# A change to a kernel

A Trainium2 kernel in Tile for eight cores. Each change is traced through the code before it is run; then its result is given, and at the end why.

## The inputs

From the reference program:

~~~python
kernel_name = 'mk_xattn_seq_d1_seqx_r2_03d48e'
~~~

The reference program's inputs, by name, type and shape, before any split over the cores:

~~~text
x: bfloat16 [4, 1024, 1024]
ctx_2048: bfloat16 [4, 1601, 1024]
mask_Bx1xSxS2_ff0: bfloat16 [4, 1, 1024, 1601]
L0_xattn_Wq: bfloat16 [1024, 1024]
L0_xattn_bq: bfloat16 [1024]
L0_xattn_Wk: bfloat16 [1024, 256]
L0_xattn_bk: bfloat16 [256]
L0_xattn_Wv: bfloat16 [1024, 256]
L0_xattn_bv: bfloat16 [256]
L0_xattn_Wo: bfloat16 [1024, 1024]
L0_xattn_bo: bfloat16 [1024]
L0_xattn_gamma: bfloat16 [1024]
L0_xattn_beta: bfloat16 [1024]
~~~

## The kernel

This version passes the check below.

~~~python
from contextlib import ExitStack
from concourse import bass, mybir
from concourse.libnrt import PhysicalAddress, logical_to_physical_core_id
from concourse.kernels.custom_comms.mesh import tile_mesh_allgather_device
from concourse.masks import make_identity
from concourse.replica_groups import get_dma_mask_from_physical
F32 = mybir.dt.float32
BF16 = mybir.dt.bfloat16
AF = mybir.ActivationFunctionType
ALU = mybir.AluOpType
P = 128
S = 1601
NS = 13
H = 1024
LB = 4
EPS = 1e-6
NARMS = 128
PB = 22
PB2 = 17
SCALE = 32 ** -0.5
RZ_LO, RZ_HI = 1e-30, 1e20
MASK_OFF, MASK_LO, MASK_HI = -300.0, -60.0, 20.0
def input_shard_spec():
    return {
        "x": (("core_a", "core_b"), "hbm", None),
        "ctx_2048": (("core_a", "core_b"), None, None),
        "mask_Bx1xSxS2_ff0": (("core_a", "core_b"), None, "hbm", None),
    }
def rows(s):
    return min(P, S - s * P)
def kernel(tc, ins, outs):
    nc = tc.nc
    x = ins["x"][0]
    ctx = ins["ctx_2048"][0]
    mask = ins["mask_Bx1xSxS2_ff0"][0, 0]
    wq, wk, wv, wo = (ins["L0_xattn_W" + c] for c in "qkvo")
    bq, bk, bv, bo = (ins["L0_xattn_b" + c] for c in "qkvo")
    gamma, beta = ins["L0_xattn_gamma"], ins["L0_xattn_beta"]
    out = outs[0]
    outer = ExitStack()
    es = ExitStack()
    with outer:
        const = outer.enter_context(tc.sbuf_pool(name="const", bufs=1))
        late = outer.enter_context(ExitStack())
        ec = es.enter_context
        outer.push(es)
        two = ec(tc.sbuf_pool(name="two", bufs=2))
        four = ec(tc.sbuf_pool(name="four", bufs=4))
        pp = ec(tc.sbuf_pool(name="pp", bufs=PB))
        ps_s = ec(tc.psum_pool(name="ps_s", bufs=3))
        ps_m = ec(tc.psum_pool(name="ps_m", bufs=1))
        x_sb = const.tile([P, LB, H], BF16, name="x_sb")
        wqp = const.tile([P, 2, 8, 4, P], BF16, name="wqp")
        wk_sb = const.tile([P, 8, 256], BF16, name="wk_sb")
        wv_sb = const.tile([P, 8, 256], BF16, name="wv_sb")
        brow = const.tile([10, P], BF16, name="brow")
        bvb = const.tile([P, 256], BF16, name="bvb")
        ctxT = const.tile([P, 8, NS * P], BF16, name="ctxT")
        KT = const.tile([P, 2, NS * P], BF16, name="KT")
        V = const.tile([P, NS, 8, 34], BF16, name="V")
        biasc = const.tile([P, 10], F32, name="biasc")
        mhalf = const.tile([P, 1], F32, name="mhalf")
        epst = const.tile([P, 1], F32, name="epst")
        rzall = const.tile([P, LB, 32], F32, name="rzall")
        mok = const.tile([P, 2, LB, 2], F32, name="mok")
        mcnt = const.tile([P, 3, LB, 2], F32, name="mcnt")
        ones = const.tile([P, 1], BF16, name="ones")
        okm = const.tile([P, 2 * LB * 32 + 4 * LB], F32, name="okm")
        flags = const.tile([1, 8, 16], F32, name="flags")
        ident = const.tile([P, P], BF16, name="ident")
        blocks = [(0, P), (P, P), (2 * P, P), (3 * P, 64), (3 * P + 64, 64)]
        NB = len(blocks)
        recv = [nc.dram_tensor(f"recv{i}", [8, n, H], BF16) for i, (_, n) in enumerate(blocks)]
        cc = ec(tc.collective(replica_groups=[list(range(8))], shared_outs=[r[:] for r in recv] + [flags[:]], sems=NB + 7))
        ec(tc.manual_schedule())
        early = ExitStack()
        outer.push(early)
        pp2 = early.enter_context(tc.sbuf_pool(name="pp2", bufs=PB2, side="right"))
        ps2 = ExitStack()
        outer.push(ps2)
        ps_x = [ps2.enter_context(tc.psum_pool(name="ps_x", bufs=1))]
        x_r = x.rearrange("(b p) h -> p b h", p=P)
        wq_r = wq[:, :].rearrange("(k p) n -> p k n", p=P)
        wk_r = wk[:, :].rearrange("(k p) n -> p k n", p=P)
        wv_r = wv[:, :].rearrange("(k p) n -> p k n", p=P)
        wo_r = wo[:, :].rearrange("(k p) n -> p k n", p=P)
        ld = nc.sync.dma_start
        ctx_nat = {}
        mask_nat = {}
        wq_st = {}
        def load_ctx(s):
            t = pp2.tile([P, H], BF16, name="q")
            ctx_nat[s] = t
            n = rows(s)
            ld(out=t[:n, :], in_=ctx[s * P : s * P + n, :])
        def load_mask(lb):
            t = two.tile([P, S], BF16, name="maskn")
            mask_nat[lb] = t
            ld(out=t[:], in_=mask[lb * P : (lb + 1) * P, :])
        def load_x(lb):
            ld(out=x_sb[:, lb, :], in_=x_r[:, lb, :])
        def load_wq(c, i):
            t = pp2.tile([P, H], BF16, name="q")
            wq_st[c, i] = t
            ld(out=t[:].rearrange("p (k n) -> p k n", k=2), in_=wq_r[:, 2 * i : 2 * i + 2, c * 512 : c * 512 + 512])
        def perm_wq(c, k, op):
            op(wqp[:, c, k].rearrange("p g (j d) -> p g j d", j=4), wq_st[c, k // 2][:, (k % 2) * 512 : (k % 2) * 512 + 512].rearrange("p (j g d) -> p g j d", j=4, g=4))
        ld(out=brow[0:4, :].rearrange("g (j d) -> g j d", j=4), in_=bq[0:512].rearrange("(j g d) -> g j d", j=4, g=4))
        ld(out=brow[4:8, :].rearrange("g (j d) -> g j d", j=4), in_=bq[512:1024].rearrange("(j g d) -> g j d", j=4, g=4))
        ld(out=brow[8:10, :], in_=bk[:].rearrange("(c n) -> c n", c=2))
        load_ctx(0)
        ld(out=wk_sb[:], in_=wk_r)
        load_x(0)
        for i in range(4):
            load_wq(0, i)
        load_ctx(1)
        load_mask(0)
        load_ctx(2)
        load_ctx(3)
        load_ctx(4)
        ld(out=bvb[:], in_=bv[None, :].to_broadcast([P, 256]))
        ld(out=wv_sb[:], in_=wv_r)
        for s in range(5, 9):
            load_ctx(s)
        load_x(1)
        for i in range(4):
            load_wq(1, i)
        warm = pp.tile([P, 2, 512], BF16, name="p")[:, 0, :]
        nc.vector.memset(warm, 0.0)
        make_identity(nc, ident[:])
        nc.vector.memset(V[:, :, :, 32:33], 1.0)
        nc.vector.memset(mhalf[:], -0.5)
        nc.vector.memset(ones[:], 1.0)
        nc.vector.memset(epst[:], EPS)
        xT = {}
        QT = {}
        emT = {}
        onat = {}
        flip = [0]
        now = [-1]
        def misc(shape, dt):
            flip[0] ^= 1
            pool = ps_x[0] if ps_x and flip[0] else ps_m
            return pool.tile(shape, dt, name="m")
        def chunks(n, cost, fn):
            return [(cost, lambda i=i: fn(i)) for i in range(n)]
        def warmup(n):
            t = ps_s.tile([P, 2, 512], F32, name="s")
            for i in range(n):
                nc.tensor.matmul(t[:, i % 2, :], warm[:, 0:P], warm, start=True, stop=True)
        def bias_item():
            t = misc([P, 10], BF16)
            nc.tensor.transpose(t[:], brow[:], ident[:10, :10])
            nc.vector.tensor_copy(biasc[:], t[:])
        def xt_item(lb, op=nc.vector.tensor_copy):
            def f(i):
                t = misc([P, 8, P], BF16)
                for k in range(8):
                    nc.tensor.transpose(t[:, k, :], x_sb[:, lb, k * P : (k + 1) * P], ident[:])
                xT[lb] = four.tile([P, 8, P], BF16, name="xT")
                op(xT[lb][:], t[:])
            return chunks(1, 1024, f)
        def ct_item(s, op=nc.vector.tensor_copy):
            def f(i):
                n = rows(s)
                t = misc([P, 8, P], BF16)
                src = ctx_nat.pop(s)
                for k in range(8):
                    nc.tensor.transpose(t[:, k, :n], src[:n, k * P : (k + 1) * P], ident[:n, :n])
                op(ctxT[:, :, s * P : s * P + n], t[:, :, :n])
            return chunks(1, 1024, f)
        def q_item(lb, c):
            st = {}
            def f(i):
                if i == 0:
                    st["t"] = misc([P, 4, P], F32)
                t = st["t"]
                for k in (2 * i, 2 * i + 1):
                    for g in range(4):
                        nc.tensor.matmul(t[:, g, :], wqp[:, c, k, g, :], xT[lb][:, k, :], start=(g == 0 and k == 0), stop=(g == 3 and k == 7))
                if i == 3:
                    q = two.tile([P, 4, P], BF16, name="QT", bufs=3)
                    QT[lb, c] = q
                    nc.vector.tensor_tensor(q[:], t[:], biasc[:, 4 * c : 4 * c + 4, None].to_broadcast([P, 4, P]), ALU.add)
            return chunks(4, 1024, f)
        def qg_item(lb, c, g):
            def f(i):
                t = misc([P, P], F32)
                for k in range(8):
                    nc.tensor.matmul(t[:], wqp[:, c, k, g, :], xT[lb][:, k, :], start=k == 0, stop=k == 7)
                if g == 0:
                    QT[lb, c] = two.tile([P, 4, P], BF16, name="QT", bufs=3)
                nc.vector.tensor_scalar(QT[lb, c][:, g, :], t[:], biasc[:, 4 * c + g : 4 * c + g + 1], None, ALU.add)
            return chunks(1, 1024, f)
        def k_item(ss, c):
            st = {}
            def f(i):
                if i == 0:
                    st["t"] = misc([P, 4, P], F32)
                t = st["t"]
                s = ss[i]
                n = rows(s)
                for k in range(8):
                    nc.tensor.matmul(t[:, i, :n], wk_sb[:, k, c * P : (c + 1) * P], ctxT[:, k, s * P : s * P + n], start=(i == 0 and k == 0), stop=(i == len(ss) - 1 and k == 7))
                if i == len(ss) - 1:
                    w = sum(rows(a) for a in ss)
                    nc.vector.tensor_scalar(KT[:, c, ss[0] * P : ss[0] * P + w], t[:].rearrange("p a b -> p (a b)")[:, 0:w], biasc[:, 8 + c : 9 + c], None, ALU.add)
            return chunks(len(ss), 1024, f)
        v_done = {}
        def v_item(ss, c):
            st = {}
            def f(i):
                if i == 0:
                    st["t"] = misc([P, 4, P], F32)
                t = st["t"]
                s = ss[i]
                n = rows(s)
                for k in range(8):
                    nc.tensor.matmul(t[:n, i, :], ctxT[:, k, s * P : s * P + n], wv_sb[:, k, c * P : (c + 1) * P], start=(i == 0 and k == 0), stop=(i == len(ss) - 1 and k == 7))
                if i == len(ss) - 1:
                    m = len(ss)
                    nc.vector.tensor_tensor(
                        V[:n, ss[0] : ss[0] + m, 4 * c : 4 * c + 4, 0:32],
                        t[:n, 0:m, :].rearrange("p a (h d) -> p a h d", h=4),
                        bvb[:n, None, c * P : (c + 1) * P].to_broadcast([n, m, P]).rearrange("p a (h d) -> p a h d", h=4),
                        ALU.add,
                    )
                    v_done.update({(x, c): now[0] for x in ss})
            return chunks(len(ss), 1024, f)
        def m_item(lb, half):
            def f(i):
                if half == 0:
                    emT[lb] = four.tile([P, NS, P], BF16, name="emT")
                ss = list(range(0, 8)) if half == 0 else list(range(8, NS))
                t = misc([P, 8, P], BF16)
                for i, s in enumerate(ss):
                    n = rows(s)
                    nc.tensor.transpose(t[:n, i, :], mask_nat[lb][:, s * P : s * P + n], ident[:])
                if half == 0:
                    nc.scalar.activation(emT[lb][:, 0:8, :], t[:], AF.Exp)
                else:
                    nc.scalar.activation(emT[lb][:, 8:12, :], t[:, 0:4, :], AF.Exp)
                    nc.scalar.activation(emT[lb][:65, 12, :], t[:65, 4, :], AF.Exp)
            return chunks(1, 1024 if half == 0 else 640, f)
        def mask_range(lb, i):
            hf, kind = divmod(i, 3)
            m = mask_nat[lb][:, hf * 801 : min(S, hf * 801 + 801)]
            d = two.tile([P, 801], BF16, name="mscr", bufs=1)[:, 0 : min(801, S - hf * 801)]
            acc = mcnt[:, kind, lb, hf : hf + 1]
            if kind == 0:
                nc.vector.tensor_scalar(d, m, MASK_LO, 0.0, ALU.is_lt, ALU.add, accum_out=acc)
            elif kind == 1:
                nc.vector.tensor_scalar(d, m, MASK_OFF, 0.0, ALU.is_le, ALU.add, accum_out=acc)
            else:
                nc.vector.tensor_scalar(d, m, MASK_HI, 0.0, ALU.is_gt, ALU.add, accum_out=acc)
        def mask_ok():
            nc.vector.tensor_tensor(mok[:, 0], mcnt[:, 0], mcnt[:, 1], ALU.is_equal)
            nc.vector.tensor_scalar(mok[:, 1], mcnt[:, 2], 0.0, None, ALU.is_equal)
        phases = [(0, 0, 0, P), (1, 0, 0, P), (2, 0, 0, P), (3, 0, 0, P), (0, 1, 0, P), (1, 1, 0, P), (2, 1, 0, P), (3, 1, 0, 64), (3, 1, 64, 64)]
        steps = []
        for ph, (lb, c, l0, nl) in enumerate(phases):
            w = P // nl
            for s0 in range(0, NS, w):
                steps.append((ph, tuple(range(s0, min(NS, s0 + w)))))
        NT = len(steps)
        first = [min(t for t in range(NT) if steps[t][0] == ph) for ph in range(len(phases))]
        s_ps = {}
        p_sb = {}
        def scores(t):
            ph, ss = steps[t]
            lb, c, l0, nl = phases[ph]
            tl = [ps_s.tile([P, 2, 512], F32, name="s") for _ in range(2)]
            for i, s in enumerate(ss):
                n = rows(s)
                for j in range(4):
                    r = slice(32 * j, 32 * j + 32)
                    q = QT[lb, c][r, :, l0 : l0 + nl]
                    o = tl[j // 2][:n, j % 2, i * 4 * nl : (i + 1) * 4 * nl]
                    if nl == P:
                        q = q.rearrange("p g l -> p (g l)")
                    else:
                        o = o.rearrange("p (g l) -> p g l", g=4)
                    nc.tensor.matmul(o, KT[r, c, s * P : s * P + n], q, start=i == 0, stop=i == len(ss) - 1)
            s_ps[t] = tl
        def expo(t, h):
            ph, ss = steps[t]
            nl = phases[ph][3]
            n = rows(ss[0])
            w = len(ss) * 4 * nl
            pool = pp2 if (t < NS and h == 1) else pp
            p = pool.tile([P, 2, 512], BF16, name="q" if pool is pp2 else "p")
            p_sb[t, h] = p
            if w == 512:
                nc.scalar.activation(p[:n].rearrange("p a l -> p (a l)"), s_ps[t][h][:n].rearrange("p a l -> p (a l)"), AF.Exp, scale=SCALE)
            else:
                nc.scalar.activation(p[:n, :, 0:w], s_ps[t][h][:n, :, 0:w], AF.Exp, scale=SCALE)
        def on_pool(t, h):
            return h == 1 and t < NT - 8 and (t < 13 or t % 2 == 1)
        def mult(t, h):
            ph, ss = steps[t]
            lb, c, l0, nl = phases[ph]
            p = p_sb[t, h]
            eng = nc.gpsimd if on_pool(t, h) else nc.vector
            n = rows(ss[0])
            if nl == P:
                v = p[:n].rearrange("p a (g l) -> p (a g) l", l=P)
                eng.tensor_tensor(v, v, emT[lb][:n, ss[0], None, :].to_broadcast([n, 8, P]), ALU.mult)
            else:
                for i, s in enumerate(ss):
                    v = p[:n, :, i * 256 : i * 256 + 256].rearrange("p a (g l) -> p a g l", g=4)
                    eng.tensor_tensor(v, v, emT[lb][:n, s, None, None, l0 : l0 + nl].to_broadcast([n, 2, 4, nl]), ALU.mult)
        av_ps = {}
        av_done = {}
        def av_chunk(ph, h, t):
            lb, c, l0, nl = phases[ph]
            ss = steps[t][1]
            half = nl < P
            slot = (ph, 0) if half else (ph, h)
            opening = t == first[ph] and (h == 0 or not half)
            closing = ss[-1] == NS - 1 and (h == 1 or not half)
            if opening:
                av_ps[slot] = av_pool[0].tile([P, 8, 33], F32, name="m")
            a = av_ps[slot]
            p = p_sb.pop((t, h))
            pf = p[:].rearrange("p a l -> p (a l)")
            for si, s in enumerate(ss):
                n = rows(s)
                for i in range(4 if half else 8):
                    jj = i // 2 if half else i // 4
                    o = jj * 512 + si * 256 + (i % 2) * P if half else i * P
                    to = 4 * h + i if half else i
                    nc.tensor.matmul(
                        a[:, to, :],
                        pf[:n, o : o + P],
                        V[:n, s, 4 * c + 2 * h + jj, 0:33],
                        start=opening and si == 0 and i == 0,
                        stop=closing and si == len(ss) - 1 and i == (3 if half else 7),
                    )
            if closing:
                if half:
                    o = onat[lb, l0] = L["two"].tile([P, 8, 32], BF16, name="onh")[:]
                    rz = rzall[:, lb, 16 + l0 // 8 : 24 + l0 // 8, None]
                else:
                    if lb not in onat:
                        onat[lb] = four.tile([P, 32, 32], BF16, name="onat")
                    h0 = 16 * c + 8 * h
                    o = onat[lb][:, h0 : h0 + 8, :]
                    rz = rzall[:, lb, h0 : h0 + 8, None]
                nc.vector.reciprocal(rz, a[:, :, 32:33])
                nc.vector.tensor_tensor(o, a[:, :, 0:32], rz.to_broadcast([P, 8, 32]), ALU.mult)
                av_done[ph, 1 if half else h] = now[0]
        oT = {}
        yt = {}
        stt = {}
        L = {}
        def open_late():
            early.close()
            L["one"] = lp = late.enter_context(tc.sbuf_pool(name="late", bufs=1, side="right"))
            L["two"] = late.enter_context(tc.sbuf_pool(name="late2", bufs=2, side="right"))
            for nm, shape in (("wo", [P, 8, H]), ("bo", [P, H]), ("ga", [P, H]), ("be", [P, H])):
                L[nm] = lp.tile(shape, BF16, name="l_" + nm)
            ld(out=L["wo"][:], in_=wo_r)
            L["wop"] = lp.tile([P, 2, 2, H], BF16, name="l_wop")
            wo_p = wo[:, :].rearrange("(h jj gp g2 d) n -> h jj gp d g2 n", h=4, jj=2, gp=2, g2=2)
            for h in range(2):
                for jj in range(2):
                    for gp in range(2):
                        p0 = jj * 64 + gp * 32
                        ld(out=L["wop"][p0 : p0 + 32, h], in_=wo_p[2 + h, jj, gp])
            for nm, src in (("bo", bo), ("ga", gamma), ("be", beta)):
                ld(out=L[nm][:], in_=src[None, :].to_broadcast([P, H]))
        def ot_item(lb, k0, k1):
            def f(i):
                if lb not in oT:
                    oT[lb] = L["two"].tile([P, 8, P], BF16, name="oT")
                t = misc([P, 8, P], BF16)
                o = onat[lb][:].rearrange("p h d -> p (h d)")
                for k in range(k0, k1):
                    nc.tensor.transpose(t[:, k - k0, :], o[:, k * P : (k + 1) * P], ident[:])
                nc.vector.tensor_copy(oT[lb][:, k0:k1, :], t[:, 0 : k1 - k0, :])
            return chunks(1, 128 * (k1 - k0), f)
        def oth(key, t, op):
            oT[key] = L["two"].tile([P, 2, P], BF16, name="oTh")
            o = onat[key].rearrange("p h d -> p (h d)")
            for h in range(2):
                nc.tensor.transpose(t[:, h, :], o[:, h * P : (h + 1) * P], ident[:])
            op(oT[key][:], t[:, 0:2, :])
        def oth_item(key):
            return chunks(1, 256, lambda i: oth(key, misc([P, 8, P], BF16), nc.vector.tensor_copy))
        def oph_mm(o, key, h, hf, stop):
            for g2 in range(2):
                nc.tensor.matmul(o, oT[key][:, h, g2 * 64 : g2 * 64 + 64], L["wop"][:, h, g2, hf * 512 : hf * 512 + 512], start=False, stop=stop and g2 == 1)
        def xb_pre(lb):
            yt[lb] = two.tile([P, H], F32, name="yt", bufs=1)
            nc.gpsimd.tensor_tensor(yt[lb][:], x_sb[:, lb, :], L["bo"][:], ALU.add)
        def op_item(lb, hf):
            st = {}
            cs = slice(hf * 512, hf * 512 + 512)
            def f(i):
                if i == 0:
                    st["t"] = misc([P, 512], F32)
                t = st["t"]
                for k in (2 * i, 2 * i + 1):
                    nc.tensor.matmul(t[:], oT[lb][:, k, :], L["wo"][:, k, cs], start=k == 0, stop=k == 7)
                if i == 3:
                    if hf == 0:
                        stt[lb] = two.tile([P, 2, 6], F32, name="stt")
                    nc.vector.tensor_tensor(yt[lb][:, cs], t[:], yt[lb][:, cs], ALU.add)
                    nc.vector.bn_stats(stt[lb][:, hf, :], yt[lb][:, cs])
                    if hf == 1:
                        finish(lb, lb, P)
            return chunks(4, 1024, f)
        yc = {}
        def pre_item(hf):
            lb = LB - 1
            st = {}
            cs = slice(hf * 512, hf * 512 + 512)
            def f(i):
                if i == 0:
                    st["t"] = misc([P, 512], F32)
                t = st["t"]
                if i == 0:
                    nc.tensor.matmul(t[:], ident[:], x_sb[:, lb, cs], start=True, stop=False)
                    nc.tensor.matmul(t[:], ident[:], L["bo"][:, cs], start=False, stop=False)
                else:
                    for k in (2 * i - 2, 2 * i - 1):
                        nc.tensor.matmul(t[:], oT[lb][:, k, :], L["wo"][:, k, cs], start=False, stop=k == 3)
                if i == 2:
                    if hf == 0:
                        yc["hi"] = L["one"].tile([P, H], BF16, name="ychi")
                        yc["lo"] = L["one"].tile([P, H], BF16, name="yclo")
                    nc.vector.tensor_copy(yc["hi"][:, cs], t[:])
                    nc.vector.tensor_tensor(yc["lo"][:, cs], t[:], yc["hi"][:, cs], ALU.subtract)
            return chunks(3, 1024, f)
        def yc_add(o, l0, hf):
            cs = slice(hf * 512, hf * 512 + 512)
            nc.tensor.matmul(o, ident[:, l0 : l0 + 64], yc["hi"][:, cs], start=True, stop=False)
            nc.tensor.matmul(o, ident[:, l0 : l0 + 64], yc["lo"][:, cs], start=False, stop=False)
        def oph_item(l0, hf):
            key = (LB - 1, l0)
            st = {}
            cs = slice(hf * 512, hf * 512 + 512)
            def f(i):
                if i == 0:
                    st["t"] = misc([P, 512], F32)
                    yc_add(st["t"][:64], l0, hf)
                    return
                t = st["t"]
                oph_mm(t[:64], key, i - 1, hf, i == 2)
                if i == 2:
                    if hf == 0:
                        stt[key] = two.tile([P, 2, 6], F32, name="stt")
                        yt[key] = two.tile([P, H], F32, name="yt", bufs=1)
                    nc.vector.tensor_copy(yt[key][:64, cs], t[:64])
                    nc.vector.bn_stats(stt[key][:64, hf, :], yt[key][:64, cs])
                    if hf == 1:
                        finish(key, LB - 1, 64)
            return chunks(3, 1024, f)
        def moments(key, n):
            mv = two.tile([P, 2], F32, name="mv")
            nc.vector.bn_aggr(mv[:n], stt[key][:n].rearrange("p a b -> p (a b)"))
            ve = two.tile([P, 1], F32, name="ve")
            nc.vector.tensor_scalar(ve[:n], mv[:n, 1:2], EPS, None, ALU.add)
            rs = two.tile([P, 1], F32, name="rs")
            nc.gpsimd.tensor_tensor(rs[:n], ve[:n], mhalf[:n], ALU.pow)
            return mv, rs
        dveq = []
        def finish(key, blk, n):
            y = yt[key]
            ob = L["two"].tile([P, H], BF16, name="ob")
            st = {}
            def mom():
                st["m"] = moments(key, n)
            def center(cs):
                nc.vector.scalar_tensor_tensor(y[:n, cs], y[:n, cs], st["m"][0][:n, 0:1], L["ga"][:n, cs], ALU.subtract, ALU.mult)
            def shift(cs):
                nc.vector.scalar_tensor_tensor(ob[:n, cs], y[:n, cs], st["m"][1][:n, 0:1], L["be"][:n, cs], ALU.mult, ALU.add)
            dveq.append(mom)
            for f in (center, shift):
                for cs in (slice(0, 512), slice(512, 1024)):
                    dveq.append(lambda f=f, cs=cs: f(cs))
            dveq.append(lambda: gather(blk, ob))
        def gather(blk, ob):
            r0, n = blocks[blk]
            last = blk == NB - 1
            for arm in tc.SwitchCoreId([mybir.EngineType.Pool, mybir.EngineType.SP], n=NARMS):
                rank = arm.logical % 8
                first_id = arm.logical - rank
                phys = [logical_to_physical_core_id(first_id + r, arm.node_id_4, trn_type="TRN2") for r in range(8)]
                masks = [get_dma_mask_from_physical(phys[r], phys[0]) for r in range(8)]
                if rank == 0:
                    nc.sync.dma_start(out=out[0, r0 : r0 + n, :], in_=ob[:n])
                    if blk == 0:
                        cc.wait_entry_barrier(synchronizes=[recv[blk][:]])
                    if not last:
                        total = sum(bin(m).count("1") for m in masks[1:])
                        cc.wait_inc(cc.sems[blk], total, acquire=[recv[blk][:]])
                    for r in range(1, 8):
                        if last:
                            cc.wait_inc(cc.sems[blk + r - 1], bin(masks[r]).count("1"), acquire=[recv[blk][r]])
                        b = (r % 2) * 512 + r0
                        nc.sync.dma_start(out=out[r // 2, b : b + n, :], in_=recv[blk][r])
                else:
                    to = PhysicalAddress.from_phys(phys[0])
                    sem = cc.sems[blk + rank - 1 if last else blk]
                    cc.remote_dma(recv[blk][rank], ob[:n], remote_sem=sem, pid=to.pnc, routing_id=to.rid, dma_engine_mask=masks[rank])
        def true_max_path():
            with ExitStack() as fs:
                fe = fs.enter_context
                sb = fe(tc.sbuf_pool(name="f_sb", bufs=2))
                psa = fe(tc.psum_pool(name="f_psa", bufs=4))
                psb = fe(tc.psum_pool(name="f_psb", bufs=2))
                fe(tc.manual_schedule())
                mine = nc.dram_tensor("f_mine", [LB * P, H], BF16)
                every = nc.dram_tensor("f_every", [8 * LB * P, H], BF16)
                for lb in range(LB):
                    mk = sb.tile([P, S], BF16, name="mk")
                    nc.sync.dma_start(out=mk[:], in_=mask[lb * P : (lb + 1) * P, :])
                    t = psa.tile([P, 8, P], BF16, name="pa")
                    for k in range(8):
                        nc.tensor.transpose(t[:, k, :], x_sb[:, lb, k * P : (k + 1) * P], ident[:])
                    xt = sb.tile([P, 8, P], BF16, name="xt")
                    nc.vector.tensor_copy(xt[:], t[:])
                    on = sb.tile([P, 32, 32], BF16, name="on")
                    for c in range(2):
                        t = psa.tile([P, 4, P], F32, name="pa")
                        for g in range(4):
                            for k in range(8):
                                nc.tensor.matmul(t[:, g, :], wqp[:, c, k, g, :], xt[:, k, :], start=(g == 0 and k == 0), stop=(g == 3 and k == 7))
                        q = sb.tile([P, 4, P], BF16, name="q")
                        nc.vector.tensor_tensor(q[:], t[:], biasc[:, 4 * c : 4 * c + 4, None].to_broadcast([P, 4, P]), ALU.add)
                        for j in range(4):
                            for g in range(4):
                                r = slice(32 * j, 32 * j + 32)
                                sc = sb.tile([P, S], F32, name="sc")
                                for s0 in range(0, S, 512):
                                    n = min(512, S - s0)
                                    t = psa.tile([P, 512], F32, name="pa")
                                    nc.tensor.matmul(t[:, :n], q[r, g, :], KT[r, c, s0 : s0 + n], start=True, stop=True)
                                    nc.vector.scalar_tensor_tensor(sc[:, s0 : s0 + n], t[:, :n], SCALE, mk[:, s0 : s0 + n], ALU.mult, ALU.add)
                                top = sb.tile([P, 1], F32, name="top")
                                nc.vector.tensor_reduce(top[:], sc[:], mybir.AxisListType.X, ALU.max, negate=True)
                                pr = sb.tile([P, S], BF16, name="pr")
                                nc.scalar.activation(pr[:], sc[:], AF.Exp, bias=top[:])
                                pT = sb.tile([P, NS, P], BF16, name="pT")
                                for ss in (range(0, 8), range(8, NS)):
                                    t = psa.tile([P, 8, P], BF16, name="pa")
                                    for i, s in enumerate(ss):
                                        n = rows(s)
                                        nc.tensor.transpose(t[:n, i, :], pr[:, s * P : s * P + n], ident[:])
                                        nc.vector.tensor_copy(pT[:n, s, :], t[:n, i, :])
                                a = psb.tile([P, 33], F32, name="pb")
                                for s in range(NS):
                                    n = rows(s)
                                    nc.tensor.matmul(a[:], pT[:n, s, :], V[:n, s, 4 * c + j, 0:33], start=s == 0, stop=s == NS - 1)
                                rz = sb.tile([P, 1], F32, name="rz")
                                nc.vector.reciprocal(rz[:], a[:, 32:33])
                                nc.vector.tensor_scalar(on[:, 16 * c + 4 * j + g, :], a[:, 0:32], rz[:], None, ALU.mult)
                    t = psa.tile([P, 8, P], BF16, name="pa")
                    for k in range(8):
                        nc.tensor.transpose(t[:, k, :], on[:].rearrange("p h d -> p (h d)")[:, k * P : (k + 1) * P], ident[:])
                    ot = sb.tile([P, 8, P], BF16, name="ot")
                    nc.vector.tensor_copy(ot[:], t[:])
                    y = sb.tile([P, H], F32, name="y")
                    st = sb.tile([P, 2, 6], F32, name="st")
                    nc.vector.tensor_tensor(y[:], x_sb[:, lb, :], L["bo"][:], ALU.add)
                    for hf in range(2):
                        cs = slice(hf * 512, hf * 512 + 512)
                        t = psa.tile([P, 512], F32, name="pa")
                        for k in range(8):
                            nc.tensor.matmul(t[:], ot[:, k, :], L["wo"][:, k, cs], start=k == 0, stop=k == 7)
                        nc.vector.tensor_tensor(y[:, cs], t[:], y[:, cs], ALU.add)
                        nc.vector.bn_stats(st[:, hf, :], y[:, cs])
                    mv = sb.tile([P, 2], F32, name="mv")
                    nc.vector.bn_aggr(mv[:], st[:].rearrange("p a b -> p (a b)"))
                    rs = sb.tile([P, 1], F32, name="rs")
                    nc.vector.tensor_scalar(rs[:], mv[:, 1:2], EPS, None, ALU.add)
                    nc.gpsimd.tensor_tensor(rs[:], rs[:], mhalf[:], ALU.pow)
                    nc.vector.scalar_tensor_tensor(y[:], y[:], mv[:, 0:1], L["ga"][:], ALU.subtract, ALU.mult)
                    ob = sb.tile([P, H], BF16, name="ob")
                    nc.vector.scalar_tensor_tensor(ob[:], y[:], rs[:, 0:1], L["be"][:], ALU.mult, ALU.add)
                    nc.sync.dma_start(out=mine[lb * P : (lb + 1) * P, :], in_=ob[:])
                tile_mesh_allgather_device(tc, every[:], mine[:], replica_groups=[list(range(8))])
                nc.sync.dma_start(out=out[:, :, :].rearrange("b l h -> (b l) h"), in_=every[:])
        NZ = LB * 32
        fl = {}
        def check_z(c0, c1):
            z = rzall[:].rearrange("p a h -> p (a h)")[:, c0:c1]
            nc.gpsimd.tensor_scalar(okm[:, c0:c1], z, RZ_LO, None, ALU.is_ge)
            nc.gpsimd.tensor_scalar(okm[:, NZ + c0 : NZ + c1], z, RZ_HI, None, ALU.is_le)
        def check_early():
            check_z(0, NZ - 16)
            nc.gpsimd.tensor_copy(okm[:, 2 * NZ :], mok[:].rearrange("p a b c -> p (a b c)"))
            okr = okm[:, 0 : 2 * NZ].rearrange("p (a z) -> p a z", a=2)
            ok = const.tile([P, 2], F32, name="oke")
            fl["ok"] = ok
            nc.vector.tensor_reduce(ok[:, 0:1], okr[:, :, 0 : NZ - 16], mybir.AxisListType.XY, ALU.min)
            nc.vector.tensor_reduce(ok[:, 1:2], okm[:, 2 * NZ :], mybir.AxisListType.X, ALU.min)
        def check_last():
            check_z(NZ - 16, NZ)
            okr = okm[:, 0 : 2 * NZ].rearrange("p (a z) -> p a z", a=2)
            okl = const.tile([P, 1], F32, name="okl")
            nc.vector.tensor_reduce(okl[:], okr[:, :, NZ - 16 : NZ], mybir.AxisListType.XY, ALU.min)
            nc.vector.tensor_tensor(okl[:], okl[:], fl["ok"][:, 0:1], ALU.mult)
            okb = const.tile([P, 1], BF16, name="okb")
            nc.vector.tensor_tensor(okb[:], okl[:], fl["ok"][:, 1:2], ALU.mult)
            fl["okb"] = okb
        def send_flag():
            t = ps_m.tile([1, 1], F32, name="m")
            nc.tensor.matmul(t[:], fl["okb"][:], ones[:], start=True, stop=True)
            mine = const.tile([1, 16], F32, name="mine")
            nc.vector.tensor_copy(mine[:], t[:].to_broadcast([1, 16]))
            cc.remote_dma_broadcast_einops(flags[:], mine[:], remote_sem=cc.sems[NB + 6], repeat="R p f -> S p R f")
        def recv_flag():
            cc.wait_inc(cc.sems[NB + 6], 16, acquire=[flags[:]])
            low = const.tile([1, 1], F32, name="low")
            nc.vector.tensor_reduce(low[:], flags[:, :, 0], mybir.AxisListType.X, ALU.min)
            bad = const.tile([1, 1], mybir.dt.int32, name="bad")
            nc.vector.tensor_scalar(bad[:], low[:], float(P), None, ALU.is_lt)
            return bad
        def run(item):
            for _, f in item:
                f()
        warmup(10)
        bias_item()
        run(ct_item(0))
        run(k_item([0], 0))
        run(xt_item(0))
        for k in range(8):
            perm_wq(0, k, nc.vector.tensor_copy if k % 2 == 0 else nc.scalar.copy)
        run(q_item(0, 0))
        scores(0)
        work = []
        def add(e, d, item, ready=None):
            work.append([e, d, item, ready])
        add(0, 0, ct_item(1))
        add(0, 0, k_item([1], 0))
        add(0, 0, ct_item(2))
        for t in range(11):
            add(t, t, k_item([t + 2], 0))
            if t + 3 < NS:
                add(t, t, ct_item(t + 3))
            if t == 4:
                add(t, t + 1, xt_item(1))
            if t in (5, 6, 8, 9):
                add(t, t + 1, qg_item(1, 0, (5, 6, 8, 9).index(t)))
            if t in (3, 7, 10):
                add(t, 99, v_item([(3, 7, 10).index(t)], 0))
        add(11, 12, m_item(1, 0))
        add(11, 13, m_item(1, 1))
        for ss in ((3, 4), (5, 6), (7, 8), (9, 10), (11,), (12,)):
            add(11, 99, v_item(ss, 0))
        add(16, 23, xt_item(2))
        add(17, 24, q_item(2, 0))
        add(22, 25, m_item(2, 0))
        add(22, 26, m_item(2, 1))
        quads = [(0, 1, 2, 3), (4, 5, 6, 7), (8, 9, 10, 11), (12,)]
        add(26, 40, k_item(quads[0], 1))
        add(27, 36, xt_item(3))
        add(27, 37, q_item(3, 0))
        add(27, 40, k_item(quads[1], 1))
        add(34, 38, m_item(3, 0))
        add(34, 39, m_item(3, 1))
        add(28, 45, k_item(quads[2], 1))
        add(28, 48, k_item(quads[3], 1))
        add(36, 50, q_item(0, 1))
        for q4 in quads:
            add(36, 62, v_item(q4, 1))
        add(54, 63, q_item(1, 1))
        def done(ph):
            return lambda: av_done.get((ph, 1), 999) < now[0]
        add(60, 76, q_item(2, 1))
        add(65, 999, ot_item(0, 0, 8), done(4))
        add(65, 999, op_item(0, 0), done(4))
        add(65, 999, op_item(0, 1), done(4))
        add(73, 89, q_item(3, 1))
        add(74, 999, ot_item(3, 0, 4))
        add(74, 999, pre_item(0))
        add(74, 999, pre_item(1))
        for ph, lb in ((5, 1), (6, 2)):
            add(first[ph + 1], 999, ot_item(lb, 0, 8), done(ph))
            add(first[ph + 1], 999, op_item(lb, 0), done(ph))
            add(first[ph + 1], 999, op_item(lb, 1), done(ph))
        add(first[8], 999, oth_item((3, 0)), done(7))
        add(first[8], 999, oph_item(0, 0), lambda: done(7)() and not dveq)
        add(first[8], 999, oph_item(0, 1), done(7))
        av = []
        for ph in range(9):
            mine = [t for t in range(NT) if steps[t][0] == ph]
            if phases[ph][3] == P:
                av += [(ph, h, t) for h in range(2) for t in mine]
            else:
                av += [(ph, h, t) for t in mine for h in range(2)]
        side = {}
        def at(t, f, *a):
            side.setdefault(t, []).append((f, a))
        for s in range(9, NS):
            at(s - 8, load_ctx, s)
        for i in range(6):
            at(12 + i, mask_range, 0, i)
        at(4, load_mask, 1)
        for i in range(8):
            at(14 + i, perm_wq, 1, i, nc.vector.tensor_copy)
        at(12, load_x, 2)
        at(12, load_x, 3)
        for i in range(6):
            at(21 + i, mask_range, 1, i)
        at(18, load_mask, 2)
        for i in range(6):
            at(31 + i, mask_range, 2, i)
        at(28, load_mask, 3)
        for i in range(6):
            at(44 + i, mask_range, 3, i)
        at(51, mask_ok)
        at(NT - 4, check_early)
        for t, lb in ((63, 0), (77, 1), (90, 2)):
            at(t, xb_pre, lb)
        av_pool = []
        AV_START = 12
        def v_ok(a, t):
            return v_done.get((steps[a[2]][1][-1], phases[a[0]][1]), 999) < t
        def av_ready(a, t):
            ph, h, ta = a
            lag = 4 if on_pool(ta, h) else 3
            if t >= NT - 6:
                lag = 2
            return t >= AV_START and ta + lag <= t and v_ok(a, t) and (ta != first[ph] or (phases[ph][3] < P and h == 1) or max(av_done.values(), default=-1) < t)
        def run_av(t, n):
            used = 0
            while av and n > 0 and av_ready(av[0], t):
                if not av_pool:
                    ps2.close()
                    ps_x.clear()
                    av_pool.append(ec(tc.psum_pool(name="ps_a", bufs=1)))
                av_chunk(*av.pop(0))
                used += 264
                n -= 1
            return used
        def step_work(t, budget):
            now[0] = t
            for f, a in side.get(t, ()):
                f(*a)
            ended = 0
            for _ in range(2 if t >= first[7] else 1):
                if dveq:
                    dveq.pop(0)()
            backlog = len(p_sb)
            left = budget - run_av(t, 7 if t >= first[6] else 2 if backlog < 18 else 3 if backlog < 26 else 4)
            while work:
                e, d, item, ready = work[0]
                late_ = any(w[1] <= t for w in work)
                if not late_ and (e > t or left < 512 or (ready and not ready()) or ended >= (3 if ps_x else 1)):
                    break
                c, f = item.pop(0)
                f()
                left -= c
                if not item:
                    work.pop(0)
                    ended += 1
            if left > 264:
                run_av(t, int(left // 264))
        def p_room(t, h):
            cap = PB - 1
            while sum(1 for k in p_sb if not (k[0] < NS and k[1] == 1)) >= cap and not (t < NS and h == 1):
                if av and v_ok(av[0], 998):
                    if not av_pool:
                        run_av(t, 1)
                    else:
                        av_chunk(*av.pop(0))
                else:
                    run(work.pop(0)[2])
        for t in range(NT):
            if t == 40:
                open_late()
            p_room(t, 0)
            expo(t, 0)
            if t > 0:
                mult(t - 1, 1)
            step_work(t, 2200)
            if t + 1 < NT:
                scores(t + 1)
            p_room(t, 1)
            expo(t, 1)
            if t == 0:
                run(m_item(0, 0))
                run(m_item(0, 1))
            mult(t, 0)
        mult(NT - 1, 1)
        lb = LB - 1
        key = (lb, 64)
        while work or dveq:
            while dveq:
                dveq.pop(0)()
            if work:
                run(work.pop(0)[2])
        sq = two.tile([P, 1], F32, name="sq")
        nc.scalar.activation(sq[:], epst[:], AF.Sqrt)
        yp = [ps_s.tile([P, 2, 512], F32, name="s")[:64, 0, :]]
        yc_add(yp[0], 64, 0)
        while av:
            av_chunk(*av.pop(0))
        yp.append(ps_s.tile([P, 2, 512], F32, name="s")[:64, 0, :])
        yc_add(yp[1], 64, 1)
        oth(key, ps_s.tile([P, 8, P], BF16, name="s"), nc.scalar.copy)
        stt[key] = two.tile([P, 2, 6], F32, name="stt")
        for hf in range(2):
            for h in range(2):
                oph_mm(yp[hf], key, h, hf, h == 1)
            nc.vector.bn_stats(stt[key][:64, hf, :], yp[hf])
        mv = two.tile([P, 2], F32, name="mv")
        nc.vector.bn_aggr(mv[:64], stt[key][:64].rearrange("p a b -> p (a b)"))
        sd = two.tile([P, 1], F32, name="sd")
        nc.scalar.activation(sd[:64], mv[:64, 1:2], AF.Sqrt, bias=epst[:64])
        rs = two.tile([P, 1], F32, name="rs")
        nc.vector.reciprocal(rs[:64], sd[:64])
        nm = two.tile([P, 1], F32, name="nm")
        nc.vector.scalar_tensor_tensor(nm[:64], mv[:64, 0:1], -1.0, rs[:64], ALU.mult, ALU.mult)
        ob = L["two"].tile([P, H], BF16, name="ob")
        nn = L["two"].tile([P, H], BF16, name="oT")
        y = two.tile([P, H], F32, name="yt", bufs=1)
        A, B, C = slice(0, 512), slice(512, 768), slice(768, 1024)
        nc.scalar.activation(nn[:64, C], yp[1][:, 256:512], AF.Identity, scale=rs[:64, 0:1], bias=nm[:64, 0:1])
        nc.scalar.activation(nn[:64, B], yp[1][:, 0:256], AF.Identity, scale=rs[:64, 0:1], bias=nm[:64, 0:1])
        nc.gpsimd.tensor_tensor(nn[:64, C], nn[:64, C], L["ga"][:64, C], ALU.mult)
        nc.gpsimd.tensor_tensor(ob[:64, C], nn[:64, C], L["be"][:64, C], ALU.add)
        nc.vector.scalar_tensor_tensor(y[:64, A], yp[0], mv[:64, 0:1], L["ga"][:64, A], ALU.subtract, ALU.mult)
        nc.vector.scalar_tensor_tensor(ob[:64, A], y[:64, A], rs[:64, 0:1], L["be"][:64, A], ALU.mult, ALU.add)
        nc.vector.tensor_tensor(nn[:64, B], nn[:64, B], L["ga"][:64, B], ALU.mult)
        nc.vector.tensor_tensor(ob[:64, B], nn[:64, B], L["be"][:64, B], ALU.add)
        check_last()
        gather(NB - 1, ob)
        send_flag()
        bad = recv_flag()
        es.close()
        unsafe = nc.values_load(bad[0:1, 0:1], min_val=0, max_val=1, skip_runtime_bounds_check_because="the comparison yields 0 or 1")
        with tc.If(unsafe != 0, preferred_fallthrough_block=False):
            true_max_path()
~~~

## The check

Each version is built for the chip and then run in the instruction-level simulator with its race detector on. The run must end, and the outputs must be finite and agree with the reference within bounds. A version can fail by a data race, a semaphore race, a deadlock, NaN or inf, wrong values, a read of memory that it has not written, or a refusal by the build. The simulator fills memory that was never written with NaN and refuses most reads of bytes that still belong to an earlier tile. Tile gives a tile its slot at its first write; tiles of one tag take their slots in the order in which the code first writes them, while other ready work may be reordered; a deadlock over slots is found when the kernel is built.

## Change 1, to the kernel above

~~~diff
--- before.py
+++ after.py
@@ -256,7 +256,7 @@
         def mask_ok():
             nc.vector.tensor_tensor(mok[:, 0], mcnt[:, 0], mcnt[:, 1], ALU.is_equal)
             nc.vector.tensor_scalar(mok[:, 1], mcnt[:, 2], 0.0, None, ALU.is_equal)
-        phases = [(0, 0, 0, P), (1, 0, 0, P), (2, 0, 0, P), (3, 0, 0, P), (0, 1, 0, P), (1, 1, 0, P), (2, 1, 0, P), (3, 1, 0, 64), (3, 1, 64, 64)]
+        phases = [(0, 0, 0, P), (1, 0, 0, P), (2, 0, 0, P), (3, 0, 0, P), (0, 1, 0, P), (1, 1, 0, P), (3, 1, 0, 64), (2, 1, 0, P), (3, 1, 64, 64)]
         steps = []
         for ph, (lb, c, l0, nl) in enumerate(phases):
             w = P // nl
@@ -295,7 +295,11 @@
             else:
                 nc.scalar.activation(p[:n, :, 0:w], s_ps[t][h][:n, :, 0:w], AF.Exp, scale=SCALE)
         def on_pool(t, h):
-            return h == 1 and t < NT - 8 and (t < 13 or t % 2 == 1)
+            if h == 0 or t >= NT - 3:
+                return False
+            if t < 26:
+                return t < 13 or t % 2 == 1
+            return t % 3 != 0
         def mult(t, h):
             ph, ss = steps[t]
             lb, c, l0, nl = phases[ph]
@@ -669,21 +673,23 @@
         add(54, 63, q_item(1, 1))
         def done(ph):
             return lambda: av_done.get((ph, 1), 999) < now[0]
-        add(60, 76, q_item(2, 1))
+        add(60, first[6] - 3, q_item(3, 1))
+        add(60, 999, ot_item(3, 0, 4))
         add(65, 999, ot_item(0, 0, 8), done(4))
         add(65, 999, op_item(0, 0), done(4))
         add(65, 999, op_item(0, 1), done(4))
-        add(73, 89, q_item(3, 1))
-        add(74, 999, ot_item(3, 0, 4))
-        add(74, 999, pre_item(0))
-        add(74, 999, pre_item(1))
-        for ph, lb in ((5, 1), (6, 2)):
-            add(first[ph + 1], 999, ot_item(lb, 0, 8), done(ph))
-            add(first[ph + 1], 999, op_item(lb, 0), done(ph))
-            add(first[ph + 1], 999, op_item(lb, 1), done(ph))
-        add(first[8], 999, oth_item((3, 0)), done(7))
-        add(first[8], 999, oph_item(0, 0), lambda: done(7)() and not dveq)
-        add(first[8], 999, oph_item(0, 1), done(7))
+        add(66, 999, pre_item(0))
+        add(66, 999, pre_item(1))
+        add(first[6], first[7] - 2, q_item(2, 1))
+        add(first[6], 999, ot_item(1, 0, 8), done(5))
+        add(first[6], 999, op_item(1, 0), done(5))
+        add(first[6], 999, op_item(1, 1), done(5))
+        add(first[7], 999, oth_item((3, 0)), done(6))
+        add(first[7], 999, oph_item(0, 0), lambda: done(6)() and not dveq)
+        add(first[7], 999, oph_item(0, 1), done(6))
+        add(first[8], 999, ot_item(2, 0, 8), done(7))
+        add(first[8], 999, op_item(2, 0), lambda: done(7)() and not dveq)
+        add(first[8], 999, op_item(2, 1), done(7))
         av = []
         for ph in range(9):
             mine = [t for t in range(NT) if steps[t][0] == ph]
@@ -713,7 +719,7 @@
             at(44 + i, mask_range, 3, i)
         at(51, mask_ok)
         at(NT - 4, check_early)
-        for t, lb in ((63, 0), (77, 1), (90, 2)):
+        for t, lb in ((63, 0), (first[6], 1), (first[8] - 1, 2)):
             at(t, xb_pre, lb)
         av_pool = []
         AV_START = 12
@@ -741,7 +747,7 @@
             for f, a in side.get(t, ()):
                 f(*a)
             ended = 0
-            for _ in range(2 if t >= first[7] else 1):
+            for _ in range(2 if t >= first[6] else 1):
                 if dveq:
                     dveq.pop(0)()
             backlog = len(p_sb)
~~~

### Trace

1. The hunks, in order.
 - `phases`: the half phase (3,1,0,64) moves to index 6 and (2,1,0,P) to index 7. This alters `steps`, `first`, the AV order, and when `rzall`, `onat` and QT are written.
 - `on_pool`: more h=1 multiplies go to GpSimd, which changes the AV lag.
 - Work list: q_item(3,1), ot_item(3,0,4) and the pre_items come earlier. Block 3 finishes before block 2. Tags touched: QT, oT, yt, stt, ob and the PSUM tag m.
 - `xb_pre` times become 63, first[6] and first[8]-1 (tag yt, bufs=1).
 - dveq drains two per step from first[6].
 - `at(NT - 4, check_early)` is a context line and stays unchanged.

2. Step numbers. Phases 0 to 5 take 13 steps each, 0..77. Phase 6, with w=2, takes 7 steps, 78..84. Phase 7 takes 13, 85..97. Phase 8 takes 7, 98..104. So NT=105, first[6]=78, first[7]=85, first[8]=98, and `check_early` runs at step 101.

3. Scores and QT. Does the swap use a QT before it exists? scores(78) is issued in step 77, and q_item(3,1) has deadline 75. scores(85) is issued in step 84, and q_item(2,1) has deadline 83. The QT tag has bufs=3. Tile number 6, (3,1), can take the slot of (3,0), last read at step 51. Tile number 7, (2,1), can take that of (0,1), last read at step 64. The deadlines close this.

4. `ot_item(3, 0, 4)` has no ready test and can run from about step 62. It reads heads 0..15 of `onat[3]`, written when phase 3 closes, that is after 104 chunks. Step 62 has produced 125 p tiles and `p_room` keeps the count at 21 or less, so at least 104 are consumed before that step's `run_av`. Idle steps before 60 consume more. This closes, though the margin depends on the work backlog.

5. oT has bufs=2, with order 3, 0, 1, 2, then nn. ot_item(1) comes after pre_item(1) and op_item(0,1) in the FIFO, so both earlier tiles are finished by then. No slot cycle follows.

6. Gather order becomes blocks 0, 1, 3, 2, 4. Each block has its own `recv[blk]` and `cc.sems[blk]`, block 4 using sems 4..10 and the flag 11. `wait_entry_barrier` sits at blk 0, which is still first, and all ranks share one order. No increments of two blocks can meet one wait.

7. yt, one slot. op_item(0,1) finishes at about step 74. Its dveq tail may pass step 78, where `xb_pre(1)` first writes yt[1]. The remaining readers are VectorE shifts whose inputs come from earlier `moments`. They need nothing that GpSimd does after `xb_pre`, so GpSimd waits and VectorE proceeds.

8. yt at step 97. Traced by hand, phase 5 closes at 82, ot_item(1) runs at 83, op_item(1,1) ends at 89, dveq is empty at 92 (the `not dveq` guard), oph_item(0,0) ends at 93, and oph_item(0,1) ends at 95. Step 96 pops `mom` and one `center`. `xb_pre(2)` at 97 is then written before the second `center` and the two shifts. Is that a deadlock? Those three are VectorE work. Their inputs are stt, L and rs, and rs is computed by GpSimd in step 96, before `xb_pre(2)`. mult(97,1) on GpSimd queues behind `xb_pre`, yet no shift depends on it. So no cycle is shown.

9. `on_pool` operands: GpSimd sees only p and emT, both SBUF, which is legal. At t=102 and above the multiplies stay on VectorE. This is closed by `t >= NT - 3`.

10. check_early. `check_z(0, NZ - 16)` reads rzall columns 0..111. Columns 88..95 are lb=2, heads 24..31, because `h0 = 16 * c + 8 * h` gives 24 for c=1, h=1. They are written only by the `reciprocal` when phase 7, h=1 closes. Is that emitted before step 101's side calls? Under the old order (2,1) occupied steps 78..90; now it occupies 85..97.

11. The AV schedule at the end. Phase 7 is a full phase, so its list is all 13 h=0 chunks, then all 13 h=1 chunks.
 - Step 98: lag 3 admits h=0 up to ta=95.
 - Step 99: `t >= NT - 6` gives lag 2, so h=0 chunks 96 and 97 run and close, and av_done[7,0]=99. The h=1 opening has ta == first[7] and needs `max(av_done.values(), default=-1) < t`, which is 99 < 99, false. Nothing more runs.
 - Step 100: 99 < 100 opens h=1. `run_av(t, 7)` uses 7*264=1848 of 2200, leaving 352. The work loop breaks on `left < 512`, since every remaining deadline is 999. Then 352//264=1 more chunk. Eight of 13 are done.
 - Step 101: `step_work` first runs `side.get(t, ())`, so `check_early` is issued with five h=1 chunks, 93..97, still in `av`.

12. Could `p_room` force the missing chunks? It acts at 21 counted tiles. Before expo(98,0) the set is h=0 95..97 plus 13 h=1, that is 16. It peaks at 18 before step 99's and before step 100's AV, and is about 11 at p_room(101,0). It does not act. A larger backlog would not help either: `p_room` only brings the count down to 20, never through this phase's last chunk. Closing h=0 before step 99 would need 21 tiles with only h=0 97, 13 h=1 and at most two of step 98 left, which is 16.

13. Consequence. The builder sees the read of columns 88..95 before the write, so Tile orders the later `reciprocal` behind the read as a WAR. The GpSimd `tensor_scalar` reads rzall bytes that nothing has written. rzall has no memset and is a const tile with bufs=1. Those bytes hold the NaN fill. The comparison may turn them into 0, so NaN need not spread; the fault is the read itself.

14. The remaining end code: `check_last` reads NZ-16..NZ, lb=3 heads 16..31, from phases 6 and 8. Both are closed by `while av` before it. ot_item(2) and op_item(2) follow done(7), or run in the final `while work or dveq` loop. The latter runs `ot_item(2)` after av_chunk closure only if phase 7 is closed by then. Step 101 closes it with its five chunks, so that holds.

15. Weighing. Slot order on yt (steps 7, 8) is a possible trouble that closes on independence from GpSimd. The early check (steps 10 to 13) is met on every schedule, because program order itself puts the read first. The forecast is a read of never-written memory, with NaN on the way as the nearest alternative label.

Verdict before the run: it reads memory that it has not written, or goes out of bounds (chance of passing: 8 in 100).

### Result

The version read memory that it had not written, or went out of bounds.

~~~text
concourse.bass_interp.WorkerFailure: Worker process crashed during simulation: 2 (exit code 1), 3 (exit code 1), 4 (exit code 1), 5 (exit code 1), 7 (exit code 1)
Worker 2 raised RuntimeError: Attempt to read data for sbuf tensor rzall_124 (id: 18) accessed memory that's partially uninitialized
(The other workers' errors are in this exception's `raised`, and on stderr.)
~~~

## Why change 1 failed

Another version passed the same check. Against the failing version:

~~~diff
--- before.py
+++ after.py
@@ -718,7 +718,7 @@
         for i in range(6):
             at(44 + i, mask_range, 3, i)
         at(51, mask_ok)
-        at(NT - 4, check_early)
+        at(NT - 1, check_early)
         for t, lb in ((63, 0), (first[6], 1), (first[8] - 1, 2)):
             at(t, xb_pre, lb)
         av_pool = []
~~~

The message names `rzall`, read while partially uninitialized; it does not print the reading instruction, but the only code that reads `rzall` columns it has not itself just written is `check_z`, called here by `check_early` as `check_z(0, NZ - 16)`, columns 0 to 111. Change 1 moved `(2, 1, 0, P)` from steps 78..90 to 85..97. Its h=1 close writes columns 88 to 95 through `nc.vector.reciprocal(rz, a[:, :, 32:33])`. The call stayed at `NT - 4` = 101, where `step_work` runs side calls before `run_av`. By the hand count the h=1 chunks open only at step 100, eight run there, and five remain at 101. The read therefore precedes the write in program order, and the tile framework only orders the later write behind it. No memset covers `rzall`.

In the passing kernel phase 6 was `(2, 1, 0, P)`, finished well before 101; that order was the protection.

`at(NT - 1, check_early)` calls it at 104, after the remaining five chunks have been issued at 101. That cures the order rather than silencing the check.

A chip would read leftover SBUF there, and the code uses the result: a value outside `RZ_LO`..`RZ_HI` lowers the flag and sends the kernel into `true_max_path`, while in-range leftovers leave those columns unchecked. Not run on a chip.

The trace in hindsight. Steps 10, 11 and 13 decided it: the late phase, the AV count, and the read before the `reciprocal`. A recount of step 8 bears it out: with two pops per step, step 96 takes `mom` and one `center`, and `xb_pre(2)` follows at 97. Step 14's "heads 16..31, from phases 6 and 8" is right: phases 6 and 8 both write lb=3, c=1. The result settles the doubt of steps 10 to 13. Steps 5, 7 and 8, on slot cycles, are supported by the passing version, which keeps those lines and differs only in the `check_early` time. Step 4 rested partly on an estimate of the work backlog.

To carry over. When phases are reordered, recompute the last write of every buffer read by a call pinned to a fixed step number, counting chunks left in the deferred queue at that step and whether the call runs before the queue is drained.
